# Attention output gated by a top-two expert layer, added to the input

A Trainium2 kernel in raw Bass, and a series of changes to it. Each change is traced through the code, then its result is given.

Tokens are normalised and projected to queries, keys and values, and attention then runs over 32 units in a software pipeline: the tensor engine forms scores in PSUM banks, Vector takes maxima and normalises, and Activation computes the exponentials and evacuates banks. During the first, unrolled units Vector also works out the top-two routing piece by piece, through generators that `route` advances. Pool scatters token rows into expert order in DRAM, the experts run over pairs of sorted tiles, and Pool scatters the results back. A last loop over eight groups of four tiles adds both expert results to the normalised input, applies a tanh-based gate, multiplies by the attention output and adds to `x_all`, which SP stores. Each engine runs its own program, and hand-written semaphores with explicit counts order every buffer between engines.

## The inputs

The reference program's inputs, by name, type and shape:

~~~text
L0_attn_x: float32 [16, 256, 128]
L0_attn_w_q: float32 [128, 128]
L0_attn_w_k: float32 [8, 128]
L0_attn_w_v: float32 [8, 128]
L0_attn_w_out: float32 [128, 128]
L0_attn_softmax_scale: float32 [1]
L0_ffn_norm_scale: float32 [128]
L0_ffn_gate_w: float32 [128, 8]
L0_ffn_gate_b: float32 [8]
L0_ffn_mlp1_w: float32 [8, 128, 512]
L0_ffn_mlp1_b: float32 [8, 512]
L0_ffn_mlp2_w: float32 [8, 256, 128]
L0_ffn_mlp2_b: float32 [8, 128]
~~~

## The kernel

This version passes the check below. Parts that the changes do not touch are left out, as marked.

~~~python
from contextlib import ExitStack
import numpy as np
import concourse.bass as bass
from concourse import mybir
from concourse.alu_op_type import AluOpType as ALU
ACT = mybir.ActivationFunctionType
F32 = mybir.dt.float32
BF16 = mybir.dt.bfloat16
I32 = mybir.dt.int32
AX = mybir.AxisListType.X
P = 128
B, S, D = 16, 256, 128
HEADS = 16
DK = D // HEADS
TOKENS = B * S
TILES = TOKENS // P
GROUPS = TILES // 4
E, INNER, TOPK = 8, 256, 2
LIMIT, ALPHA, EPS = 7.0, 1.702, 1e-5
UNITS = 2 * B
HU = HEADS // 2
UCOLS = HU * S
CH = 8
KROWS = 9 * DK
MROW = 96
SORTED = TOPK * TOKENS // P + E
PAIRS = SORTED // 2
ROW = D + 4
BIG = 3.0e38
def replicated(ap, times, at):
    dims = [list(d) for d in ap.ap]
    return bass.AP(ap.tensor, ap.offset, dims[:at] + [[0, times]] + dims[at:])
def await_ge(eng, semaphore, value, passed):
    eng.wait_ge(semaphore, value)
    if not isinstance(value, int):
        eng.sem_inc(passed, 1)
def build(nc, x, wq, w24, wout, nscale, gate_b, w1, b1, w2, b2, scale, out):
    ctx = ExitStack()
    with ctx:
        def sb(name, shape, dt=F32):
            return ctx.enter_context(nc.sbuf_tensor(name, shape, dt))
        def sem(name):
            return ctx.enter_context(nc.semaphore(name))
        q_dram = nc.dram_tensor("q_dram", [B, 3, P, S], BF16, kind="Internal").ap()
        bias_dram = nc.dram_tensor("bias_dram", [3, E * 2 * INNER + E * D], BF16, kind="Internal").ap()
        sorted_dram = nc.dram_tensor("sorted_dram", [SORTED * P, ROW], F32, kind="Internal").ap()
        y_dram = nc.dram_tensor("y_dram", [TOPK * TOKENS + SORTED * P, D], F32, kind="Internal").ap()
# ... lines 48 to 134 left out
        ps = ctx.enter_context(nc.psum_tensor("ps", [P, 8, 512], F32))
        ex_bank = [ps[:, 0, :], ps[:, 1, :], ps[:, 5, :]]
        mx_bank = [ps[:, 2, :], ps[:, 3, :], ps[:, 6, :]]
        BANKS = ((0, 1, 2, 0, 1, 2, 0, 1), (2, 0, 1, 2, 0, 1, 2, 1))
        pv_bank = ps[:, 4, :]
        key_bank = [ps[:, 6, :], ps[:, 7, :], pv_bank, ex_bank[2]]
        onT_ps, s_ps = ps[:, 7, 0:S], ps[:, 7, 0:2 * D]
        mT_ps = ps[:, 7, S:S + S // 2].bitcast(BF16)[0:3 * HU, :]
        names = """x_in0 x_in1 x_in2 x_in3 wp_in w_in w2_in w1_in w24_ok pad_in ident_ok krow_in const_in stat var_ok std_ok ms_ok rms_ok xn_ok xT_ps xT_sb q_ps q_sb kv_ps kv_sb
            krow_ok kst_ps kst_sb v_ok bias_ok bias_w bias_r dve ones_in
            qpart q_w0 q_w1 qs_in0 qs_in1 qs_in2 qs_in3 km_in0 km_in1 ke_in0 ke_in1 v_in0 v_in1
            max_ps max_ok mpart mT_ps mT_sb m_in0 m_in1 exp_ps exp_ok pv_ok oT_sb oT_ps inv_ok on_ok onT_ps onT_sb
            s_ps s_ok oh_ok rank_ps rank_sb e_ok e_exp route_ok prow pool_row scat0 scat1
            xs_in0 xs_in1 xs_in2 xs_in3 xsT_ps xsT_sb h_ps g_ok l_ok th_ok gt_ok hid_ok hT_ps hT_sb y_ps y_ok dest_ok p_ok y_out0 y_out1 y_out2 y_out3
            yb_in0 yb_in1 yb_in2 yb_in3 f_ok fth_ok fy_ok silu_ok so_ok o_ok out_done pool_passed sp_passed pe_passed""".split()
        m = {n: sem(n) for n in names}
        q_w = [m["q_w0"], m["q_w1"]]
        qs_in = [m[f"qs_in{i}"] for i in range(4)]
        km_in, ke_in, v_in = ([m[f"{n}_in{i}"] for i in range(2)] for n in ("km", "ke", "v"))
        m_in = [m["m_in0"], m["m_in1"]]
        xs_in = [m[f"xs_in{i}"] for i in range(4)]
        yb_in = [m[f"yb_in{i}"] for i in range(4)]
        scat = [m["scat0"], m["scat1"]]
        y_out = [m[f"y_out{i}"] for i in range(4)]
        x_in = [m[f"x_in{i}"] for i in range(4)]
        N_WP, N_W = 4, 5
        TURN_O_AT, PROJECT_AT, TURN_M_AT, TURN_ON_AT, VALUES_AT = 1, 1, 4, 7, (6, 7)
        EVAC_S_AT, EVAC_M_AT, EVAC_ON_AT = 2, 3, 7
        HALF_AT = 2
        NORM_AT = 2
        QT = TILES // 4
        def f_of(g):
            return fb[:, g % 4, :, :]
        def attention(eng, step):
            for u in range(-2, 4):
                step(u, u)
            with eng.Fori(1, UNITS // 4 - 1) as it:
                for r in range(4):
                    step(4 * it + r, 4 + r)
            for u in range(UNITS - 4, UNITS):
                step(u, u)
        def last_and_first(attend, expert):
            for i in range(3):
                attend(UNITS + i, UNITS + i)
                expert(i - 1, i - 1)
        def experts(eng, step):
            for q in range(2, 8):
                step(q, q)
            with eng.Fori(2, PAIRS // 4 - 1) as it:
                for r in range(4):
                    step(4 * it + r, 8 + r)
            for q in range(PAIRS - 4, PAIRS + 2):
                step(q, q)
        block = ctx.enter_context(nc.Block())
        @block.sync
        def _(sp):
            xv = x.rearrange("(t p) d -> p t d", p=P)
            for h in range(4):
                sp.dma_start(x_all[:, QT * h:QT * h + QT, :], xv[:, QT * h:QT * h + QT, :]).then_inc(x_in[h], 16)
            for dst, src in (
                (bias_in[:, 0:32], b1.rearrange("(p c) -> p c", p=P)),
                (bias_in[:, 32:40], b2.rearrange("(p c) -> p c", p=P)),
                (ns_row[:, :], nscale.rearrange("(a d) -> a d", a=1).to_broadcast([P, D])),
                (gb_row[:, :], gate_b.rearrange("(a d) -> a d", a=1).to_broadcast([P, E])),
                (wout_sb[:, :], wout),
            ):
                sp.dma_start(dst, src).then_inc(m["w_in"], 16)
            def load_q(u, n, g, gn):
                await_ge(sp, q_w[gn % 2], 32 * (g // 2) + 32, m["sp_passed"])
                if n >= 4:
                    await_ge(sp, m["exp_ps"], CH * (u - 3), m["sp_passed"])
                src = q_dram[bass.ds(2 * g + (n % 4) // 2, 1)].rearrange("a i (d h) s -> (a i d) (h s)", d=DK)
                src = src[:, (n % 2) * UCOLS:(n % 2 + 1) * UCOLS]
                sp.dma_start(qs[0:KROWS, n % 4, :], replicated(src, 3, 0)).then_inc(qs_in[n % 4], 16)
            def load_k(dst, b, s):
                sp.dma_start(dst, k_stack[:, bass.ds(b * S, S)]).then_inc(s, 16)
            def load_v(b, n):
                sp.dma_start(v_use[:, n % 2, :, :], v_all[:, bass.ds(2 * b, 2), :]).then_inc(v_in[n % 2], 16)
            await_ge(sp, m["ones_in"], 1, m["sp_passed"])
            for u in range(3):
                load_q(u, u, 0, 0)
            await_ge(sp, m["kst_sb"], 1, m["sp_passed"])
            await_ge(sp, m["v_ok"], 1, m["sp_passed"])
            load_k(k_max[:, 0, :], 0, km_in[0])
            load_k(k_max[:, 1, :], 1, km_in[1])
            load_k(k_exp[:, 0, :], 0, ke_in[0])
            load_v(0, 0)
            def load_early(n):
                if n < 4:
# ... lines 224 to 226 left out
                    sp.dma_start(sorted_dram.rearrange("(t p) c -> p t c", p=P)[:, at:at + SORTED // 4, :],
                                 replicated(pad_row[:, :], SORTED // 4, 1)).then_inc(m["pad_in"], 16)
                else:
                    if n == 4:
# ... lines 231 to 235 left out
            def turn(u, n):
                if n >= 0:
                    loads(u, n)
                if -1 <= n <= UNITS - 2:
                    await_ge(sp, m["mT_sb"], u + 2, m["sp_passed"])
                    sp.dma_start(qs[MROW:MROW + 3, (n + 1) % 4, :], m_T[:, (n + 1) % 2, :]
                                 ).then_inc(m_in[(n + 1) % 2], 16)
            def loads(u, n):
                if n + 3 < UNITS:
                    load_q(u + 3, n + 3, (u - n % 4) // 4 + (n % 4 + 3) // 4, n // 4 + (n % 4 + 3) // 4)
                if n % 2 == 0 and n // 2 + 2 < B:
                    await_ge(sp, m["max_ps"], CH * (u + 2), m["sp_passed"])
                    if n < 4:
                        sp.wait_ge(m["kst_sb"], 4)
                    load_k(k_max[:, (n // 2) % 2, :], (u - n % 2) // 2 + 2, km_in[(n // 2) % 2])
                if n % 2 == 0 and n // 2 + 1 < B:
                    if n >= 2:
                        await_ge(sp, m["exp_ps"], CH * u, m["sp_passed"])
                    load_k(k_exp[:, (n // 2 + 1) % 2, :], (u - n % 2) // 2 + 1, ke_in[(n // 2 + 1) % 2])
                if n % 2 == 1 and n // 2 + 1 < B:
                    if n >= 3:
                        await_ge(sp, m["pv_ok"], u - 1, m["sp_passed"])
                    else:
                        sp.wait_ge(m["v_ok"], 2)
# ... lines 260 to 277 left out
            for u in range(24, UNITS):
                turn(u, u)
            await_ge(sp, scat[0], 8 * TOPK * TILES, m["sp_passed"])
            await_ge(sp, scat[1], 8 * TOPK * TILES, m["sp_passed"])
            def load_sorted(q, n):
                if n >= 4:
                    await_ge(sp, m["xsT_ps"], q - 3, m["sp_passed"])
                    await_ge(sp, m["p_ok"], q - 3, m["sp_passed"])
                    await_ge(sp, m["dest_ok"], 3 * (q - 3), m["sp_passed"])
                sp.dma_start(xs[:, n % 4, :, :],
                             sorted_dram[bass.ds(q * 2 * P, 2 * P), :].rearrange("(t p) c -> p t c", p=P)
                             ).then_inc(xs_in[n % 4], 16)
# ... lines 290 to 292 left out
                for r in range(4):
                    load_sorted(4 * it + r, 4 + r)
            for r in range(4):
                await_ge(sp, y_out[r], 4 * SORTED, m["sp_passed"])
            yv = y_dram[0:TOPK * TOKENS, :].rearrange("(t p k) d -> p t (k d)", p=P, k=TOPK)
            ov = out.rearrange("(t p) d -> p t d", p=P)
            for g in range(4):
                sp.dma_start(yb[:, g, :, :], yv[:, 4 * g:4 * g + 4, :]).then_inc(yb_in[g], 16)
            for g in range(GROUPS):
                if g + 4 < GROUPS:
                    sp.wait_ge(m["f_ok"], g + 1)
                    sp.dma_start(yb[:, g, :, :], yv[:, 4 * g + 16:4 * g + 20, :]).then_inc(yb_in[g], 16)
                sp.wait_ge(m["o_ok"], g + 1)
                sp.dma_start(ov[:, 4 * g:4 * g + 4, :], x_all[:, 4 * g:4 * g + 4, :]).then_inc(m["out_done"], 16)
            await_ge(sp, m["out_done"], 16 * GROUPS, m["sp_passed"])
        @block.gpsimd
        def _(pool):
            gp = nc.gpsimd
            count = [0]
            def link(ins):
                count[0] += 1
                ins.then_inc(m["prow"], 1)
                await_ge(pool, m["prow"], count[0], m["pool_passed"])
            link(gp.memset(ones_f[:, :], 1.0))
            link(gp.affine_select(out=ident[:, :], in_=ones_f[:, :], compare_op=ALU.is_equal, fill=0.0, base=0,
# ... lines 318 to 340 left out
            for i in range(8):
                gp.memset(pow8[:, i:i + 1], float(8 ** i))
            gp.memset(scan[:, :, :], 0.0).then_inc(m["const_in"], 1)
            def split_q(g, n):
                r = n % 2
                qv = q_all[:, bass.ds(g * 512, 512)]
                await_ge(pool, m["q_sb"], g + 1, m["pool_passed"])
                if n >= 2:
                    await_ge(pool, q_w[r], 32 * ((g - r) // 2), m["pool_passed"])
                gp.tensor_copy(q_parts[:, r, 0, :], qv).then_inc(m["qpart"], 1)
                await_ge(pool, m["qpart"], 4 * g + 1, m["pool_passed"])
                gp.tensor_tensor(q_rest[:, r, :], qv, q_parts[:, r, 0, :], ALU.subtract).then_inc(m["qpart"], 1)
                await_ge(pool, m["qpart"], 4 * g + 2, m["pool_passed"])
                gp.tensor_copy(q_parts[:, r, 1, :], q_rest[:, r, :]).then_inc(m["qpart"], 1)
                await_ge(pool, m["qpart"], 4 * g + 3, m["pool_passed"])
                gp.tensor_tensor(q_parts[:, r, 2, :], q_rest[:, r, :], q_parts[:, r, 1, :],
                                 ALU.subtract).then_inc(m["qpart"], 1)
                await_ge(pool, m["qpart"], 4 * g + 4, m["pool_passed"])
                for b in range(2):
                    gp.dma_start(q_dram[bass.ds(2 * g + b, 1)].rearrange("a i p s -> p (a i) s"),
                                 q_parts[:, r, :, b * S:(b + 1) * S]).then_inc(q_w[r], 16)
            PER = 6
            def scatter(t, n):
                r = n % 2
                done = PER * t
                if n >= 2:
                    await_ge(pool, scat[r], 32 * ((t - r) // 2), m["pool_passed"])
                gp.tensor_copy(r_col[:, r, :], lnb[:, 1, bass.ds(t, 1)]).then_inc(m["pool_row"], 1)
                gp.tensor_tensor(t_raw[:, r, :], xn_all[:, bass.ds(t, 1), :].rearrange("p a d -> p (a d)"),
# ... lines 370 to 372 left out
                gp.tensor_copy(row_st[:, r, :, D:D + 2], meta[:, bass.ds(t, 1), :, :].rearrange("p a k c -> p (a k) c")
                               ).then_inc(m["pool_row"], 1)
                await_ge(pool, m["pool_row"], done + 4, m["pool_passed"])
                for k in range(TOPK):
                    gp.tensor_scalar(row_st[:, r, k, 0:D], t_raw[:, r, :], r_col[:, r, :], 1.0,
                                     ALU.mult, ALU.mult).then_inc(m["pool_row"], 1)
                await_ge(pool, m["pool_row"], done + PER, m["pool_passed"])
                for k in range(TOPK):
                    gp.indirect_dma_start(out=sorted_dram, out_offset=bass.IndirectOffsetOnAxis(ap=pos_st[:, r, k:k + 1], axis=0),
                                          in_=row_st[:, r, k, :], in_offset=None).then_inc(scat[r], 16)
            split_q(0, 0)
            split_q(1, 1)
            with pool.Fori(1, GROUPS // 2) as it:
                for h in range(2):
                    split_q(2 * it + h, 2 + h)
            await_ge(pool, m["route_ok"], 1, m["pool_passed"])
            await_ge(pool, m["pad_in"], 64, m["pool_passed"])
            await_ge(pool, m["w_in"], 16 * N_W, m["pool_passed"])
            for t in range(4):
                scatter(t, t)
# ... lines 393 to 397 left out
            def prepare(q, n):
                r = n % 4
                await_ge(pool, xs_in[r], 16 * ((q - r) // 4) + 16, m["pool_passed"])
                if n >= 4:
                    await_ge(pool, y_out[r], 32 * ((q - r) // 4), m["pool_passed"])
                gp.tensor_tensor(pad_at[:, r, :], xs[:, r, :, D + 2], tile_no[:, bass.ds(2 * q, 2)], ALU.mult
                                 ).then_inc(m["dest_ok"], 1)
                await_ge(pool, m["dest_ok"], 3 * q + 1, m["pool_passed"])
                gp.tensor_tensor(pad_at[:, r, :], xs[:, r, :, D], pad_at[:, r, :], ALU.add).then_inc(m["dest_ok"], 1)
                await_ge(pool, m["dest_ok"], 3 * q + 2, m["pool_passed"])
                if n >= 4:
                    await_ge(pool, m["y_ok"], 2 * (q - 3), m["pool_passed"])
                gp.tensor_copy(p_st[:, r, :], xs[:, r, :, D + 1]).then_inc(m["p_ok"], 1)
                gp.tensor_copy(dest_i[:, r, :], pad_at[:, r, :]).then_inc(m["dest_ok"], 1)
                await_ge(pool, m["dest_ok"], 3 * q + 3, m["pool_passed"])
            def send(q, n):
                r = n % 4
                await_ge(pool, m["y_ok"], 2 * q + 2, m["pool_passed"])
                for t in range(2):
                    gp.indirect_dma_start(out=y_dram, out_offset=bass.IndirectOffsetOnAxis(ap=dest_i[:, r, t:t + 1], axis=0),
                                          in_=ys[:, r, t, :], in_offset=None).then_inc(y_out[r], 16)
            for q in range(2):
                prepare(q, q)
            for q in range(2):
                send(q, q)
                prepare(q + 2, q + 2)
            with pool.Fori(1, PAIRS // 4) as it:
                for r in range(4):
                    send(4 * it + r - 2, 2 + r)
                    prepare(4 * it + r, 4 + r)
            for q in range(PAIRS - 2, PAIRS):
                send(q, q)
            for g in range(GROUPS):
                await_ge(pool, m["so_ok"], g + 1, m["pool_passed"])
                gp.tensor_tensor(x_all[:, 4 * g:4 * g + 4, :], x_all[:, 4 * g:4 * g + 4, :], f_of(g), ALU.add
                                 ).then_inc(m["o_ok"], 1)
        @block.scalar
        def _(act):
            sc = nc.scalar
            projections = (
                (ns_col[:, :], nscale.rearrange("(d a) -> d a", a=1)),
                (w24_sb[:, :], w24), (wq_sb[:, :], wq),
                (sc_col[:, :], scale.rearrange("(a d) -> a d", a=1).to_broadcast([P, 1])),
            )
            for dst, src in projections:
                act.dma_start(dst, src).then_inc(m["wp_in"], 16)
            def deviation(h):
                act.wait_ge(m["var_ok"], h + 1)
                sc.activation(lnb[:, 3, QT * h:QT * h + QT], lnb[:, 2, QT * h:QT * h + QT], ACT.Sqrt
                              ).then_inc(m["std_ok"], 1)
            def evac_xT(g):
                act.wait_ge(m["xT_ps"], g + 1)
                if g >= 2:
                    act.wait_ge(m["kv_ps"], g - 1)
                sc.activation(xnT[:, g % 2, :], ps[:, g % 2, :], ACT.Copy).then_inc(m["xT_sb"], 1)
            def evac_q(g):
                act.wait_ge(m["q_ps"], g + 1)
                sc.activation(q_all[:, g * 512:(g + 1) * 512], ps[:, 2 + g % 2, :], ACT.Identity,
                              scale=sc_col[:, 0:1]).then_inc(m["q_sb"], 1)
            def evac_kv(g):
                act.wait_ge(m["kv_ps"], g + 1)
                sc.activation(kvg[:, 4 * g:4 * g + 4, :], ps[:, 4 + g % 2, 0:96].rearrange("p (t c) -> p t c", t=4),
                              ACT.Copy).then_inc(m["kv_sb"], 1)
            def evac_kst(i):
                act.wait_ge(m["kst_ps"], i + 1)
                sc.activation(k_stack[:, i * 1024:(i + 1) * 1024], key_bank[i].bitcast(BF16),
                              ACT.Copy).then_inc(m["kst_sb"], 1)
# ... lines 465 to 471 left out
                    act.wait_ge(m["wp_in"], 16 * N_WP)
                if g >= 1:
                    evac_q(g - 1)
                    evac_kv(g - 1)
                if g < 3:
                    deviation(g + 1)
                if g == 6:
                    evac_kst(0)
                    evac_kst(1)
            def evac_roots():
                act.wait_ge(m["ms_ok"], 1)
                sc.activation(lnb[:, 5, :], lnb[:, 4, :], ACT.Sqrt).then_inc(m["rms_ok"], 1)
            def choice_exp():
                act.wait_ge(m["e_ok"], 1)
                sc.activation(rs[:, 5, :], rs[:, 4, :], ACT.Exp).then_inc(m["e_exp"], 1)
            def step(u, n):
                if 0 <= n < UNITS:
                    between(u, n)
                    for k in range(CH):
                        act.wait_ge(m["exp_ps"], CH * u + k + 1)
                        if k == 0 and n >= 2:
                            act.wait_ge(m["pv_ok"], u - 1)
                        sc.activation(probs[:, n % 2, k, :], ex_bank[BANKS[n % 2][k]], ACT.Exp).then_inc(m["exp_ok"], 1)
                        if k == EVAC_S_AT:
                            evac_s(u, n)
                        if k == EVAC_M_AT and n <= UNITS - 2:
                            evac_m(u, n)
                        if k == EVAC_ON_AT:
                            evac_on(u, n)
                else:
                    if n == -2:
                        evac_kst(2)
                        evac_kst(3)
                        evac_roots()
                    evac_s(u, n)
                    between(u, n)
                    if -1 <= n <= UNITS - 2:
                        evac_m(u, n)
                    if n == -1:
                        choice_exp()
                    evac_on(u, n)
            def between(u, n):
                if 0 <= n - 2 < UNITS:
                    act.wait_ge(m["pv_ok"], u - 1)
                    if n - 2 >= 2:
                        act.wait_ge(m["oT_ps"], u - 3)
                    sc.activation(o_T[:, n % 2, :], pv_bank, ACT.Copy).then_inc(m["oT_sb"], 1)
            def evac_m(u, n):
                act.wait_ge(m["mT_ps"], u + 2)
                if n + 1 >= 2:
                    act.wait_ge(m_in[(n + 1) % 2], 16 * ((u + 1 - (n + 1) % 2) // 2))
                sc.activation(m_T[:, (n + 1) % 2, :], mT_ps, ACT.Copy
                              ).then_inc(m["mT_sb"], 1)
            def evac_on(u, n):
                if n % 2 == 1 and 0 <= n - 3 < UNITS:
                    act.wait_ge(m["onT_ps"], (u - 1) // 2)
                    sc.activation(o_nT[:, :], onT_ps, ACT.Copy).then_inc(m["onT_sb"], 1)
            def evac_s(u, n):
                if n % 2 == 0 and 0 <= n - 4 < UNITS:
                    act.wait_ge(m["s_ps"], (u - 2) // 2)
                    if n == 4:
                        act.wait_ge(m["route_ok"], 1)
                    sc.activation(s_all[:, bass.ds(u - 4, 2), :], s_ps.rearrange("p (t d) -> p t d", t=2),
                                  ACT.Copy, scale=0.5).then_inc(m["s_ok"], 1)
            attention(act, step)
            def expert(q, n):
                if 0 <= n - 2 < PAIRS:
                    act.wait_ge(m["hT_ps"], q - 1)
                    if n - 2 >= 1:
                        act.wait_ge(m["y_ps"], q - 2)
                    sc.activation(hT, ps[:, 5, :], ACT.Copy, scale=0.5).then_inc(m["hT_sb"], 1)
                if 0 <= n + 1 < PAIRS:
                    act.wait_ge(m["xsT_ps"], q + 2)
                    if n == -1:
                        act.wait_ge(m["pv_ok"], UNITS - 1)
                    if n + 1 >= 2:
                        act.wait_ge(m["h_ps"], q)
                    sc.activation(xT[:, (n + 1) % 2, :], ps[:, 6, 0:256], ACT.Copy).then_inc(m["xsT_sb"], 1)
                if 0 <= n < PAIRS:
                    act.wait_ge(m["g_ok"], q + 1)
                    if n >= 2:
                        act.wait_ge(m["gt_ok"], q - 1)
                    sc.activation(th[:, n % 2, :], glu[:, n % 2, :], ACT.Tanh, scale=ALPHA / 2).then_inc(m["th_ok"], 1)
                if 0 <= n - 2 < PAIRS:
                    act.wait_ge(m["y_ps"], q - 1)
# ... lines 557 to 564 left out
            for g in range(GROUPS):
                act.wait_ge(m["f_ok"], g + 1)
                sc.activation(fb[:, 4 + g % 4, :, :], f_of(g), ACT.Tanh, scale=0.5).then_inc(m["fth_ok"], 1)
        @block.tensor
        def _(pe):
            te = nc.tensor
            pe.wait_ge(m["ident_ok"], 1)
            def turn_keys(i):
                pe.wait_ge(m["krow_ok"], i // 2 + 1)
                for t in range(8):
                    last = te.transpose(key_bank[i].bitcast(BF16)[:, t * P:(t + 1) * P],
                                        k_rows[:, 8 * i + t, :], ident_b[:, :])
                last.then_inc(m["kst_ps"], 1)
# ... lines 578 to 608 left out
            def chunks_since(n, k):
                return 1 + (BANKS[1 - n % 2] + BANKS[n % 2][:k])[::-1].index(BANKS[n % 2][k])
            def scores_exp(u, n, k):
                tt, j = k // 4, k % 4
                if k == 0:
                    pe.wait_ge(m_in[n % 2], 16 * ((u - n % 2) // 2) + 16)
                    pe.wait_ge(ke_in[(n // 2) % 2], 16 * ((u - n % 4) // 4) + 16)
                bank, since = BANKS[n % 2][k], chunks_since(n, k)
                if n > 0 or k >= since:
                    pe.wait_ge(m["exp_ok"], CH * u + k - since + 1)
                te.matmul(ex_bank[bank], k_exp[:, (n // 2) % 2, tt * P:(tt + 1) * P],
                          qs[:, n % 4, j * 512:(j + 1) * 512], start=True, stop=True).then_inc(m["exp_ps"], 1)
# ... lines 621 to 647 left out
            def turn_m(u, n):
                if not -1 <= n <= UNITS - 2:
                    return
                pe.wait_ge(m["mpart"], 5 * (u + 2))
                if n % 2 == 0 and n >= 4:
                    pe.wait_ge(m["s_ok"], (u - 2) // 2)
                elif n >= 0:
                    pe.wait_ge(m["mT_sb"], u + 1)
                for st in range(2):
                    last = te.transpose(mT_ps[:, st * P:(st + 1) * P],
                                        m_parts[:, (n + 1) % 2, st, :, :].rearrange("p i h -> p (i h)"), ident_b[:, :])
                last.then_inc(m["mT_ps"], 1)
            def ranks():
                pe.wait_ge(m["oh_ok"], 1)
                te.matmul(pv_bank[:, 0:256], before[:, :], oh_b[:, :], start=True, stop=True)
                te.matmul(pv_bank[:, 256:512], ones_b[:, :], oh_b[:, :], start=True, stop=True
                          ).then_inc(m["rank_ps"], 1)
            def turn_o(u, n):
                if 0 <= n - 2 < UNITS:
                    pe.wait_ge(m["oT_sb"], u - 1)
                    for i in range(4):
                        last = te.transpose(pv_bank[:, i * P:(i + 1) * P], o_T[:, n % 2, i * P:(i + 1) * P], ident[:, :])
                    last.then_inc(m["oT_ps"], 1)
            def turn_on(u, n):
                if n % 2 == 1 and 0 <= n - 3 < UNITS:
                    pe.wait_ge(m["on_ok"], 2 * (u - 1))
                    pe.wait_ge(m["mT_sb"], (u + 2) if n <= UNITS - 2 else UNITS)
                    for st in range(2):
                        last = te.transpose(onT_ps[:, st * P:(st + 1) * P], o_n[:, st, :], ident[:, :])
                    last.then_inc(m["onT_ps"], 1)
            def project(u, n):
                if n % 2 == 0 and 0 <= n - 4 < UNITS:
                    pe.wait_ge(m["onT_sb"], (u - 2) // 2)
                    for st in range(2):
                        last = te.matmul(s_ps[:, st * D:(st + 1) * D], o_nT[:, st * P:(st + 1) * P], wout_sb[:, :],
                                         start=True, stop=True)
                    last.then_inc(m["s_ps"], 1)
            def step(u, n):
                for k in range(CH):
                    if 0 <= n < UNITS:
                        scores_exp(u, n, k)
                    if n + 2 < UNITS:
                        scores_max(u + 2, n + 2, k)
                    if n == -2 and k == 4:
                        turn_keys(2)
                        turn_keys(3)
                    if k == PROJECT_AT:
                        project(u, n)
                    if k == TURN_O_AT:
                        turn_o(u, n)
                    if k == 2 and n == 1:
                        ranks()
                    if k == TURN_M_AT:
                        turn_m(u, n)
                    if k == TURN_ON_AT:
                        turn_on(u, n)
                    if k in VALUES_AT and 0 <= n - 1 < UNITS:
                        values(u - 1, n - 1, VALUES_AT.index(k))
# ... lines 706 to 763 left out
        def _(dve):
            ve = nc.vector
            count = [0]
            def link(ins):
                count[0] += 1
                ins.then_inc(m["dve"], 1)
                dve.wait_ge(m["dve"], count[0])
# ... lines 771 to 782 left out
            def norm(h):
                dve.wait_ge(m["std_ok"], h + 1)
                link(ve.reciprocal(lnb[:, 0, QT * h:QT * h + QT], lnb[:, 3, QT * h:QT * h + QT]))
                for t in range(QT * h, QT * h + QT):
                    ve.tensor_scalar(xn_all[:, t, :], x_all[:, t, :], mv[:, t, 0:1], lnb[:, 0, t:t + 1],
                                     ALU.subtract, ALU.mult).then_inc(m["xn_ok"], 1)
# ... lines 789 to 814 left out
            def second_half():
                key_rows(1)
                link(ve.tensor_tensor(lnb[:, 6, :], mv[:, :, 1], rstd, ALU.mult))
                link(ve.tensor_tensor(lnb[:, 7, :], lnb[:, 6, :], rstd, ALU.mult))
                ve.tensor_scalar(lnb[:, 4, :], lnb[:, 7, :], EPS, None, ALU.add).then_inc(m["ms_ok"], 1)
                dve.wait_ge(m["w_in"], 16 * N_W)
                link(ve.tensor_copy(bias_parts[:, 0, :], bias_in[:, :]))
                link(ve.tensor_tensor(bias_rest[:, 0, :], bias_in[:, :], bias_parts[:, 0, :], ALU.subtract))
                link(ve.tensor_copy(bias_parts[:, 1, :], bias_rest[:, 0, :]))
                ve.tensor_tensor(bias_parts[:, 2, :], bias_rest[:, 0, :], bias_parts[:, 1, :], ALU.subtract).then_inc(m["bias_ok"], 1)
            def t3(i):
                return rt[:, i, :].rearrange("p (t e) -> p t e", e=E)
            def over_e(col):
                return replicated(col, E, 2)
            def over_t(row):
                return replicated(row, TILES, 1)
            def mark(ins):
                count[0] += 1
                ins.then_inc(m["dve"], 1)
            def best_two():
                dve.wait_ge(m["const_in"], 2)
                dve.wait_ge(m["rms_ok"], 1)
                mark(ve.reciprocal(rms, lnb[:, 5, :]))
                yield
# ... lines 839 to 855 left out
                yield
                ve.tensor_tensor(rs[:, 4, :], rs[:, 2, :], rs[:, 0, :], ALU.subtract).then_inc(m["e_ok"], 1)
                mark(ve.tensor_tensor(t3(6), t3(5), over_e(rs[:, 2, :]), ALU.is_equal))
                yield
# ... lines 860 to 864 left out
                yield
                ve.tensor_tensor(oh_b[:, :], rt[:, 4, :], rt[:, 8, :], ALU.add).then_inc(m["oh_ok"], 1)
                dve.wait_ge(m["e_exp"], 1)
                mark(ve.tensor_scalar(rs[:, 6, :], rs[:, 5, :], 1.0, None, ALU.add))
                yield
# ... lines 870 to 872 left out
                ve.tensor_tensor(meta[:, :, 1, 1], rs[:, 7, :], rs[:, 5, :], ALU.mult)
            def sorted_places():
                pad = 16 * E
                tot = t3(0)
                rank = t3(1)
                dve.wait_ge(m["rank_ps"], 1)
                ve.tensor_copy(rt[:, 1, :], pv_bank[:, 0:256])
                ve.tensor_copy(rt[:, 0, :], pv_bank[:, 256:512]).then_inc(m["rank_sb"], 1)
                dve.wait_ge(m["rank_sb"], 1)
                mark(ve.tensor_copy(scan[:, 0, pad:], tot.rearrange("p t e -> p (t e)")))
                yield
                src = 0
                for d in (1, 2, 4, 8, 16):
                    mark(ve.tensor_tensor(scan[:, 1 - src, pad:], scan[:, src, pad:],
                                          scan[:, src, pad - d * E:pad - d * E + TILES * E], ALU.add))
                    yield
                    src = 1 - src
                incl = scan[:, src, pad:].rearrange("p (t e) -> p t e", e=E)
                counts = scan[:, src, pad + (TILES - 1) * E:]
                mark(ve.tensor_tensor(t3(9), incl, tot, ALU.subtract))
                yield
                mark(ve.tensor_tensor(t3(10), t3(9), rank, ALU.add))
                yield
                mark(ve.memset(nt[:, :, :], 0.0))
                yield
                mark(ve.tensor_tensor(cmp_n[:, :, :], replicated(counts, TILES, 2), replicated(steps128[:, :], E, 1), ALU.is_gt))
                yield
                mark(ve.tensor_reduce(nt[:, 0, 8:16], cmp_n[:, :, :], AX, ALU.add))
                yield
                for i, d in enumerate((1, 2, 4)):
                    mark(ve.tensor_tensor(nt[:, i + 1, 8:16], nt[:, i, 8:16], nt[:, i, 8 - d:16 - d], ALU.add))
                    yield
                mark(ve.tensor_tensor(nt[:, 4, 8:16], nt[:, 3, 8:16], nt[:, 0, 8:16], ALU.subtract))
                yield
                mark(ve.tensor_scalar(nt[:, 5, 8:16], nt[:, 4, 8:16], float(P), None, ALU.mult))
                yield
                mark(ve.tensor_tensor(t3(11), t3(10), over_t(nt[:, 5, 8:16]), ALU.add))
                yield
                for k, oh in enumerate((4, 8)):
                    mark(ve.tensor_tensor(t3(9), t3(oh), t3(11), ALU.mult))
                    yield
                    mark(ve.tensor_reduce(rs[:, 8 + k, :], t3(9), AX, ALU.add))
                    yield
                    ve.tensor_copy(pos_i[:, :, k], rs[:, 8 + k, :])
                mark(ve.tensor_tensor(cmp_t[:, :, :], replicated(tile_no[:, :], E, 2),
                                      replicated(nt[:, 3, 8:16], SORTED, 1), ALU.is_ge))
                yield
                mark(ve.tensor_reduce(cmp_s[:, :], cmp_t[:, :, :], AX, ALU.add))
                yield
                mark(ve.tensor_scalar(eid_f[:, 4:4 + SORTED], cmp_s[:, :], float(E - 1), None, ALU.min))
                yield
                for h, at in enumerate((4, 0)):
                    tiles8 = eid_f[:, at:at + 80].rearrange("p (i j) -> p i j", j=8)
                    mark(ve.tensor_tensor(eid_p[:, :, :], tiles8, replicated(pow8[:, :], 10, 1), ALU.mult))
                    yield
                    mark(ve.tensor_reduce(eid_s[:, h, :], eid_p[:, :, :], AX, ALU.add))
                    yield
                ve.tensor_copy(eid_i[:, :, :], eid_s[0:1, :, :]).then_inc(m["route_ok"], 1)
            routing = [best_two(), sorted_places()]
            def advance(part):
                dve.wait_ge(m["dve"], count[0])
                return next(part, True)
            def route(n, k):
                if n < 1:
                    advance(routing[0])
                elif n > 1 or k >= 4:
                    advance(routing[1])
# ... lines 940 to 959 left out
            def split_m(u, n, stage):
                r = n % 2
                mx = maxes[:, r, :, :]
                if stage == 0:
                    dve.wait_ge(m["max_ok"], CH * u + CH)
                    if n >= 2:
                        dve.wait_ge(m["mT_ps"], u - 1)
                    ve.tensor_scalar(m_parts[:, r, :, 0, :], mx, -1.0, None, ALU.mult).then_inc(m["mpart"], 1)
                elif stage == 1:
                    dve.wait_ge(m["mpart"], 5 * u + 1)
                    ve.tensor_tensor(m_rest[:, r, 0, :, :], mx, m_parts[:, r, :, 0, :], ALU.add).then_inc(m["mpart"], 1)
                    dve.wait_ge(m["mpart"], 5 * u + 2)
                    ve.tensor_scalar(m_parts[:, r, :, 1, :], m_rest[:, r, 0, :, :], -1.0, None, ALU.mult
# ... lines 973 to 980 left out
            def step(u, n):
                if n + 2 < UNITS:
                    for k in range(CH):
                        st, j = k // 4, k % 4
                        dve.wait_ge(m["max_ps"], CH * (u + 2) + k + 1)
                        ve.tensor_reduce(maxes[:, n % 2, st, 2 * j:2 * j + 2],
                                         mx_bank[BANKS[n % 2][k]].rearrange("p (e t) -> p e t", e=2), AX, ALU.max
                                         ).then_inc(m["max_ok"], 1)
                        if n == -2 and k == HALF_AT:
                            second_half()
                        if n < 4 and (n > -2 or k > HALF_AT + 1):
                            route(n, k)
                        if k < 2 and n > -2:
                            split_m(u + 1, n + 1, k + 1)
                        if k in (NORM_AT, NORM_AT + 1):
                            normalise(u, n, k - NORM_AT)
                    split_m(u + 2, n + 2, 0)
                    if n == 3:
                        while not advance(routing[1]):
                            pass
                else:
                    if n == UNITS - 2:
                        split_m(u + 1, n + 1, 1)
                        split_m(u + 1, n + 1, 2)
                    normalise(u, n, 0)
                    normalise(u, n, 1)
            attention(dve, step)
            def expert(q, n):
# ... lines 1009 to 1017 left out
                if n >= 2:
                    dve.wait_ge(m["gt_ok"], q - 1)
                    dve.wait_ge(m["hid_ok"], q - 1)
                ve.tensor_scalar(g3, hb[:, :, 0:INNER], LIMIT, None, ALU.min).then_inc(m["g_ok"], 1)
                ve.tensor_scalar(l3, hb[:, :, INNER:], LIMIT, -LIMIT, ALU.min, ALU.max).then_inc(m["l_ok"], 1)
                dve.wait_ge(m["g_ok"], q + 1)
                dve.wait_ge(m["th_ok"], q + 1)
                ve.scalar_tensor_tensor(gt[:, r, :], th[:, r, :], 1.0, glu[:, r, :], ALU.add, ALU.mult).then_inc(m["gt_ok"], 1)
                dve.wait_ge(m["gt_ok"], q + 1)
                dve.wait_ge(m["l_ok"], q + 1)
                if n >= 2:
                    dve.wait_ge(m["hT_ps"], q - 1)
                ve.scalar_tensor_tensor(hid[:, r, :], lin[:, r, :], 1.0, gt[:, r, :], ALU.add, ALU.mult).then_inc(m["hid_ok"], 1)
            last_and_first(step, expert)
            experts(dve, expert)
            dve.wait_ge(m["s_ok"], B)
            def add_up(g, choice):
                f = f_of(g)
                if choice == 0:
                    dve.wait_ge(yb_in[g % 4], 16 * (g // 4) + 16)
                    if g >= 4:
                        dve.wait_ge(m["o_ok"], g - 3)
                    ve.tensor_tensor(f, xn_all[:, 4 * g:4 * g + 4, :], yb[:, g % 4, :, 0:D], ALU.add).then_inc(m["fy_ok"], 1)
                else:
                    dve.wait_ge(m["fy_ok"], g + 1)
                    ve.tensor_tensor(f, f, yb[:, g % 4, :, D:2 * D], ALU.add).then_inc(m["f_ok"], 1)
            add_up(0, 0)
            add_up(0, 1)
            for g in range(GROUPS):
                f = f_of(g)
                if g + 1 < GROUPS:
                    add_up(g + 1, 0)
                dve.wait_ge(m["f_ok"], g + 1)
                dve.wait_ge(m["fth_ok"], g + 1)
                ve.scalar_tensor_tensor(f, fb[:, 4 + g % 4, :, :], 1.0, f, ALU.add, ALU.mult).then_inc(m["silu_ok"], 1)
                if g + 1 < GROUPS:
                    add_up(g + 1, 1)
                dve.wait_ge(m["silu_ok"], g + 1)
                ve.tensor_tensor(f, f, s_all[:, 4 * g:4 * g + 4, :], ALU.mult).then_inc(m["so_ok"], 1)
def kernel(L0_attn_x, L0_attn_w_q, L0_attn_w_k, L0_attn_w_v, L0_attn_w_out, L0_attn_softmax_scale,
           L0_ffn_norm_scale, L0_ffn_gate_w, L0_ffn_gate_b, L0_ffn_mlp1_w, L0_ffn_mlp1_b, L0_ffn_mlp2_w,
# ... lines 1059 to 1081 left out
    args = [nc.dram_tensor(k, v.shape, mybir.dt.from_np(v.dtype), kind="ExternalInput").ap() for k, v in arrays.items()]
    out = nc.dram_tensor("out_0", (TOKENS, D), F32, kind="ExternalOutput").ap()
# ... lines 1084 to 1087 left out
~~~

## The check

Each version is built for the chip and then run in the instruction-level simulator with its race detector on. The run must end, and the outputs must be finite and agree with the reference within bounds. A version can fail by a data race (a PSUM bank conflict among them), a semaphore race, a deadlock, NaN or inf, wrong values, a read of memory that it has not written, or a refusal by the build. The simulator fills memory that was never written with NaN and refuses most reads of bytes that still belong to an earlier tile.

## Change 1, to the kernel above

This one passes the check and is taken as given; a later change starts from it.

~~~diff
--- before.py
+++ after.py
@@ -478,12 +478,12 @@
                 if g == 6:
                     evac_kst(0)
                     evac_kst(1)
-            def evac_roots():
-                act.wait_ge(m["ms_ok"], 1)
-                sc.activation(lnb[:, 5, :], lnb[:, 4, :], ACT.Sqrt).then_inc(m["rms_ok"], 1)
-            def choice_exp():
-                act.wait_ge(m["e_ok"], 1)
-                sc.activation(rs[:, 5, :], rs[:, 4, :], ACT.Exp).then_inc(m["e_exp"], 1)
+            evac_kst(2)
+            evac_kst(3)
+            act.wait_ge(m["ms_ok"], 1)
+            sc.activation(lnb[:, 5, :], lnb[:, 4, :], ACT.Sqrt).then_inc(m["rms_ok"], 1)
+            act.wait_ge(m["e_ok"], 1)
+            sc.activation(rs[:, 5, :], rs[:, 4, :], ACT.Exp).then_inc(m["e_exp"], 1)
             def step(u, n):
                 if 0 <= n < UNITS:
                     between(u, n)
@@ -499,16 +499,10 @@
                         if k == EVAC_ON_AT:
                             evac_on(u, n)
                 else:
-                    if n == -2:
-                        evac_kst(2)
-                        evac_kst(3)
-                        evac_roots()
                     evac_s(u, n)
                     between(u, n)
                     if -1 <= n <= UNITS - 2:
                         evac_m(u, n)
-                    if n == -1:
-                        choice_exp()
                     evac_on(u, n)
             def between(u, n):
                 if 0 <= n - 2 < UNITS:
~~~

## Change 2, to the kernel above

~~~diff
--- before.py
+++ after.py
@@ -146,7 +146,7 @@
             max_ps max_ok mpart mT_ps mT_sb m_in0 m_in1 exp_ps exp_ok pv_ok oT_sb oT_ps inv_ok on_ok onT_ps onT_sb
             s_ps s_ok oh_ok rank_ps rank_sb e_ok e_exp route_ok prow pool_row scat0 scat1
             xs_in0 xs_in1 xs_in2 xs_in3 xsT_ps xsT_sb h_ps g_ok l_ok th_ok gt_ok hid_ok hT_ps hT_sb y_ps y_ok dest_ok p_ok y_out0 y_out1 y_out2 y_out3
-            yb_in0 yb_in1 yb_in2 yb_in3 f_ok fth_ok fy_ok silu_ok so_ok o_ok out_done pool_passed sp_passed pe_passed""".split()
+            yb_in0 yb_in1 yb_in2 yb_in3 f_ok fth_ok fy_ok fp_ok silu_ok so_ok o_ok out_done pool_passed sp_passed pe_passed""".split()
         m = {n: sem(n) for n in names}
         q_w = [m["q_w0"], m["q_w1"]]
         qs_in = [m[f"qs_in{i}"] for i in range(4)]
@@ -163,6 +163,8 @@
         HALF_AT = 2
         NORM_AT = 2
         QT = TILES // 4
+        def on_pool(g):
+            return g in (2, 4, 6)
         def f_of(g):
             return fb[:, g % 4, :, :]
         def attention(eng, step):
@@ -428,6 +430,12 @@
             for q in range(PAIRS - 2, PAIRS):
                 send(q, q)
             for g in range(GROUPS):
+                if on_pool(g + 2):
+                    pool.wait_ge(yb_in[(g + 2) % 4], 16 * ((g + 2) // 4) + 16)
+                    if g >= 2:
+                        pool.wait_ge(m["o_ok"], g - 1)
+                    gp.tensor_tensor(f_of(g + 2), xn_all[:, 4 * g + 8:4 * g + 12, :], yb[:, (g + 2) % 4, :, 0:D], ALU.add
+                                     ).then_inc(m["fp_ok"], 1)
                 await_ge(pool, m["so_ok"], g + 1, m["pool_passed"])
                 gp.tensor_tensor(x_all[:, 4 * g:4 * g + 4, :], x_all[:, 4 * g:4 * g + 4, :], f_of(g), ALU.add
                                  ).then_inc(m["o_ok"], 1)
@@ -1033,13 +1041,16 @@
             dve.wait_ge(m["s_ok"], B)
             def add_up(g, choice):
                 f = f_of(g)
-                if choice == 0:
+                if choice == 0 and on_pool(g):
+                    dve.wait_ge(m["fp_ok"], g // 2)
+                elif choice == 0:
                     dve.wait_ge(yb_in[g % 4], 16 * (g // 4) + 16)
                     if g >= 4:
                         dve.wait_ge(m["o_ok"], g - 3)
                     ve.tensor_tensor(f, xn_all[:, 4 * g:4 * g + 4, :], yb[:, g % 4, :, 0:D], ALU.add).then_inc(m["fy_ok"], 1)
                 else:
-                    dve.wait_ge(m["fy_ok"], g + 1)
+                    if not on_pool(g):
+                        dve.wait_ge(m["fy_ok"], sum(not on_pool(i) for i in range(g + 1)))
                     ve.tensor_tensor(f, f, yb[:, g % 4, :, D:2 * D], ALU.add).then_inc(m["f_ok"], 1)
             add_up(0, 0)
             add_up(0, 1)
~~~

The change gives the first add of groups 2, 4 and 6 in the final phase to Pool, announced by a new semaphore `fp_ok`. Two things are to be checked: whether the counts awaited on `fp_ok` and `fy_ok` in `add_up` match the increments of the groups each engine handles, and whether `f_of(g + 2)` is written only after every access to that slot's earlier group has finished.

`GROUPS` is 8, and `on_pool(g + 2)` is true in Pool's trips 0, 2 and 4, so `fp_ok` becomes 1, 2 and 3 for groups 2, 4 and 6. Vector waits for `g // 2`, which is 1, 2 and 3. Vector increments `fy_ok` for groups 0, 1, 3, 5 and 7, and the `sum` yields 1, 2, 3, 4 and 5 for them. The counts match. For a Pool group the wait on `fp_ok` in `add_up(g, 0)` precedes the second add in Vector's program.

Group 4 takes slot 0 from group 0, and group 6 takes slot 2 from group 2; group 2 has no earlier group. Pool waits for `o_ok` at 1 and 3 first, and both come from adds into `x_all` issued in earlier trips. Each such add waited for `so_ok`; that multiply follows `silu_ok`, whose instruction follows Activation's read through `fth_ok`. Every access to the old group is finished.

SP reloads `yb[:, 2, :, :]` after `f_ok` at 3, which lies behind `fp_ok` at 1, so Pool's read there is over too.

Verdict: it passes the check.

Result: the version passed the check.

## Change 3, on top of change 2

~~~diff
--- before.py
+++ after.py
@@ -432,8 +432,6 @@
             for g in range(GROUPS):
                 if on_pool(g + 2):
                     pool.wait_ge(yb_in[(g + 2) % 4], 16 * ((g + 2) // 4) + 16)
-                    if g >= 2:
-                        pool.wait_ge(m["o_ok"], g - 1)
                     gp.tensor_tensor(f_of(g + 2), xn_all[:, 4 * g + 8:4 * g + 12, :], yb[:, (g + 2) % 4, :, 0:D], ALU.add
                                      ).then_inc(m["fp_ok"], 1)
                 await_ge(pool, m["so_ok"], g + 1, m["pool_passed"])
~~~

The change removes Pool's wait on `o_ok` before its add into `f_of(g + 2)`. Two things are to be checked: whether Pool's read of `f_of(g - 2)` in its add into `x_all` is finished, partition by partition, before the same slot is overwritten, and whether the Activation and Vector accesses to that slot are ordered before the write by the remaining waits on `so_ok` and `yb_in`.

In trips 0 and 1 Pool adds `f_of(0)` and `f_of(1)` into `x_all`, each incrementing `o_ok`. In trip 2 it writes `f_of(4)`, which is `fb[:, 0, :, :]`, the slot read in trip 0. Between them stand waits for `so_ok` at 2 and `yb_in[0]` at 32. SP issues that reload after `f_ok` at 1 and ahead of its own wait for `o_ok` at 1. The second `so_ok` comes from Vector's trip 1, while Vector first waits on `o_ok` in `add_up(5, 0)`. Neither wait carries the completion of Pool's read, so the write races with it.

Activation's read of `f_of(0)` precedes `fth_ok`, and Vector's last access increments `so_ok` to 1, which Pool awaited in trip 0. Those accesses are ordered.

The GPSIMD Engine Reference of the Trainium skill says that core k serves the same 16 partitions of every instruction and begins the next after its share. By that account each partition would be read before it is overwritten; the simulator's rule, which wants a semaphore, is broken all the same.

Verdict: it fails with a data race.

Result: the version failed with a data race.

~~~text
RaceCondition: Single-core race (core 0)
WRITE(qs) without proper synchronization with prior op READ(qs) which is Pool instruction #555, but this WRITE is only synchronized with Pool instructions through #554.
Prior Instruction I-1423 :  PL TensorTensor wait:S[so_ok]>=1 out=[dt.float32@x_all_set:[[4096, 128], [1, 512]]] in=[dt.float32@x_all_set:[[4096, 128], [1, 512]], dt.float32@qs_set:[[4096, 128], [1, 512]]] op=AluOpType.add  update:S[o_ok]++1
Current Instruction I-1427 :  PL TensorTensor wait:S[yb_in0]>=32 out=[dt.float32@qs_set:[[4096, 128], [1, 512]]] in=[dt.float32@xn_all_set+2048:[[4096, 128], [1, 512]], dt.float32@q_all_set:[[4096, 128], [256, 4], [1, 128]]] op=AluOpType.add  update:S[fp_ok]++1
~~~

## Change 4, to the kernel above

~~~diff
--- before.py
+++ after.py
@@ -191,14 +191,6 @@
             xv = x.rearrange("(t p) d -> p t d", p=P)
             for h in range(4):
                 sp.dma_start(x_all[:, QT * h:QT * h + QT, :], xv[:, QT * h:QT * h + QT, :]).then_inc(x_in[h], 16)
-            for dst, src in (
-                (bias_in[:, 0:32], b1.rearrange("(p c) -> p c", p=P)),
-                (bias_in[:, 32:40], b2.rearrange("(p c) -> p c", p=P)),
-                (ns_row[:, :], nscale.rearrange("(a d) -> a d", a=1).to_broadcast([P, D])),
-                (gb_row[:, :], gate_b.rearrange("(a d) -> a d", a=1).to_broadcast([P, E])),
-                (wout_sb[:, :], wout),
-            ):
-                sp.dma_start(dst, src).then_inc(m["w_in"], 16)
             def load_q(u, n, g, gn):
                 await_ge(sp, q_w[gn % 2], 32 * (g // 2) + 32, m["sp_passed"])
                 if n >= 4:
@@ -299,11 +291,10 @@
             for g in range(4):
                 sp.dma_start(yb[:, g, :, :], yv[:, 4 * g:4 * g + 4, :]).then_inc(yb_in[g], 16)
             for g in range(GROUPS):
+                await_ge(sp, m["o_ok"], g + 1, m["sp_passed"])
+                sp.dma_start(ov[:, 4 * g:4 * g + 4, :], x_all[:, 4 * g:4 * g + 4, :]).then_inc(m["out_done"], 16)
                 if g + 4 < GROUPS:
-                    sp.wait_ge(m["f_ok"], g + 1)
                     sp.dma_start(yb[:, g, :, :], yv[:, 4 * g + 16:4 * g + 20, :]).then_inc(yb_in[g], 16)
-                sp.wait_ge(m["o_ok"], g + 1)
-                sp.dma_start(ov[:, 4 * g:4 * g + 4, :], x_all[:, 4 * g:4 * g + 4, :]).then_inc(m["out_done"], 16)
             await_ge(sp, m["out_done"], 16 * GROUPS, m["sp_passed"])
         @block.gpsimd
         def _(pool):
@@ -439,8 +430,17 @@
                 (w24_sb[:, :], w24), (wq_sb[:, :], wq),
                 (sc_col[:, :], scale.rearrange("(a d) -> a d", a=1).to_broadcast([P, 1])),
             )
+            others = (
+                (bias_in[:, 0:32], b1.rearrange("(p c) -> p c", p=P)),
+                (bias_in[:, 32:40], b2.rearrange("(p c) -> p c", p=P)),
+                (ns_row[:, :], nscale.rearrange("(a d) -> a d", a=1).to_broadcast([P, D])),
+                (gb_row[:, :], gate_b.rearrange("(a d) -> a d", a=1).to_broadcast([P, E])),
+                (wout_sb[:, :], wout),
+            )
             for dst, src in projections:
                 act.dma_start(dst, src).then_inc(m["wp_in"], 16)
+            for dst, src in others:
+                act.dma_start(dst, src).then_inc(m["w_in"], 16)
             def deviation(h):
                 act.wait_ge(m["var_ok"], h + 1)
                 sc.activation(lnb[:, 3, QT * h:QT * h + QT], lnb[:, 2, QT * h:QT * h + QT], ACT.Sqrt
~~~

The change issues the five `w_in` loads from Activation's queue instead of SP's, and in the final loop reloads `yb` after the output store, with no wait on `f_ok`. Two things are to be checked: whether `o_ok` at `g + 1` implies that both reads of `yb[:, g, :, :]` have finished, and whether `o_ok` can reach that count without the reload that now follows it.

Pool's add for group g increments `o_ok` to g + 1 after waiting for `so_ok` at g + 1. That multiply on Vector follows the waits for `silu_ok` and, before it, `f_ok` at g + 1. `f_ok` is raised by the second add, which reads `D:2 * D` of the `yb` slot after `fy_ok` at g + 1, raised by the first add, which reads `0:D`. Both reads of `yb[:, g, :, :]` are therefore finished when SP reloads it.

The reload of slot g serves group g + 4, whose `add_up(g + 4, 0)` Vector reaches in trip g + 3. `o_ok` at g + 1 needs Vector's trips 0 to g, which touch groups up to g + 1. For `o_ok` at 4 that is group 4 and `yb_in[0]` at 32, issued after `o_ok` at 1. Each wait needs only earlier reloads.

The five `w_in` loads stand before Activation's first wait and give 80, the `16 * N_W` awaited; by the DMA page of the Trainium skill the full count means that all data has landed.

Verdict: it passes the check.

Result: the version passed the check.

## Change 5, on top of change 1

~~~diff
--- before.py
+++ after.py
@@ -146,7 +146,7 @@
             max_ps max_ok mpart mT_ps mT_sb m_in0 m_in1 exp_ps exp_ok pv_ok oT_sb oT_ps inv_ok on_ok onT_ps onT_sb
             s_ps s_ok oh_ok rank_ps rank_sb e_ok e_exp route_ok prow pool_row scat0 scat1
             xs_in0 xs_in1 xs_in2 xs_in3 xsT_ps xsT_sb h_ps g_ok l_ok th_ok gt_ok hid_ok hT_ps hT_sb y_ps y_ok dest_ok p_ok y_out0 y_out1 y_out2 y_out3
-            yb_in0 yb_in1 yb_in2 yb_in3 f_ok fth_ok fy_ok silu_ok so_ok o_ok out_done pool_passed sp_passed pe_passed""".split()
+            yb_in0 yb_in1 yb_in2 yb_in3 f_ok fth_ok fy_ok fp_ok silu_ok so_ok o_ok out_done pool_passed sp_passed pe_passed""".split()
         m = {n: sem(n) for n in names}
         q_w = [m["q_w0"], m["q_w1"]]
         qs_in = [m[f"qs_in{i}"] for i in range(4)]
@@ -163,6 +163,8 @@
         HALF_AT = 2
         NORM_AT = 2
         QT = TILES // 4
+        def on_pool(g):
+            return g in (2, 4, 6)
         def f_of(g):
             return fb[:, g % 4, :, :]
         def attention(eng, step):
@@ -428,6 +430,12 @@
             for q in range(PAIRS - 2, PAIRS):
                 send(q, q)
             for g in range(GROUPS):
+                if on_pool(g + 2):
+                    pool.wait_ge(yb_in[(g + 2) % 4], 16 * ((g + 2) // 4) + 16)
+                    if g >= 2:
+                        pool.wait_ge(m["o_ok"], g - 1)
+                    gp.tensor_tensor(f_of(g + 2), xn_all[:, 4 * g + 8:4 * g + 12, :], yb[:, (g + 2) % 4, :, 0:D], ALU.add
+                                     ).then_inc(m["fp_ok"], 1)
                 await_ge(pool, m["so_ok"], g + 1, m["pool_passed"])
                 gp.tensor_tensor(x_all[:, 4 * g:4 * g + 4, :], x_all[:, 4 * g:4 * g + 4, :], f_of(g), ALU.add
                                  ).then_inc(m["o_ok"], 1)
@@ -1027,13 +1035,16 @@
             dve.wait_ge(m["s_ok"], B)
             def add_up(g, choice):
                 f = f_of(g)
-                if choice == 0:
+                if choice == 0 and on_pool(g):
+                    dve.wait_ge(m["fp_ok"], g // 2)
+                elif choice == 0:
                     dve.wait_ge(yb_in[g % 4], 16 * (g // 4) + 16)
                     if g >= 4:
                         dve.wait_ge(m["o_ok"], g - 3)
                     ve.tensor_tensor(f, xn_all[:, 4 * g:4 * g + 4, :], yb[:, g % 4, :, 0:D], ALU.add).then_inc(m["fy_ok"], 1)
                 else:
-                    dve.wait_ge(m["fy_ok"], g + 1)
+                    if not on_pool(g):
+                        dve.wait_ge(m["fy_ok"], sum(not on_pool(i) for i in range(g + 1)))
                     ve.tensor_tensor(f, f, yb[:, g % 4, :, D:2 * D], ALU.add).then_inc(m["f_ok"], 1)
             add_up(0, 0)
             add_up(0, 1)
~~~

The change moves the first add of groups 2, 4 and 6 in the final phase from Vector to Pool, with a new semaphore `fp_ok`. Two things are to be checked: whether Pool's waits on `yb_in` and `o_ok` ahead of `so_ok` form no cycle with Vector's wait on `fp_ok`, and whether SP reloads a `yb` slot only after Pool's read of it has finished.

Pool's trip 0 waits for `yb_in[2]` at 16, a load SP issues before its loop. Trips 2 and 4 wait for `o_ok` at 1 and 3, raised by adds Pool issued in trips 0 and 2. `yb_in[0]` at 32 needs `f_ok` at 1, from `add_up(0, 1)` ahead of Vector's loop. `yb_in[2]` at 32 needs `o_ok` at 2 and `f_ok` at 3, and the latter needs `fp_ok` at 1, from Pool's trip 0. Vector waits for `fp_ok` at 1, 2 and 3 in its trips 1, 3 and 5, while Pool reaches trips 0, 2 and 4 after `so_ok` at 0, 2 and 4. Each of these waits points to an earlier trip or to work ahead of the loops, and Pool's wait for `so_ok` at g + 1 needs Vector's trip g, which waits for no Pool trip after g - 1, so no cycle closes.

Pool reads `yb[:, 2, :, :]` for group 2 before `fp_ok` becomes 1. Vector awaits that ahead of the add that raises `f_ok` to 3, and SP reloads the slot after `f_ok` at 3. Groups 4 and 6 read the second loads, and `g + 4 < GROUPS` ends reloading at g = 3. No reload overtakes a read by Pool.

Verdict: it passes the check.

Result: the version passed the check.
